# Graph layer: normalised nodes, edge MLP, per-destination maximum and residual

A Trainium2 kernel in raw Bass, and a series of changes to it. Each change is traced through the code, then its result is given.

The kernel normalises node features into `h_sb`, stores them in `h_dram`, and splits the 400,000 edges into four lanes of 100,000, walked in 101 pairs of blocks. GpSimd gathers source rows by indirect DMA for all pairs but the last four, TensorE looks the remaining source rows up with one-hot matmuls and runs the two-layer MLP, and ScalarE applies the Relu. VectorE keeps running maxima over edges of equal destination, and SP stores them to `run_max`. GpSimd then gathers the row of each node's last edge, VectorE adds bias and residual, and a short closing step repairs the three nodes at the lane boundaries. Everything is raw engine code ordered by explicit semaphores, 16 per DMA and mostly 1 per compute instruction.

## The inputs

The reference program's inputs, by name, type and shape:

~~~text
x: float32 [12500, 32]
src: int32 [400000]
dst: int32 [400000]
edge_attr_32: float32 [400000, 32]
L0_gnn_W1: float32 [96, 64]
L0_gnn_b1: float32 [64]
L0_gnn_W2: float32 [64, 32]
L0_gnn_b2: float32 [32]
~~~

## The kernel

This version passes the check below. Parts that the changes do not touch are left out, as marked.

~~~python
from contextlib import ExitStack
import concourse.bass as bass
from concourse import mybir
F32, F32R, BF16 = mybir.dt.float32, mybir.dt.float32r, mybir.dt.bfloat16
I16, I32, U32 = mybir.dt.int16, mybir.dt.int32, mybir.dt.uint32
ALU = mybir.AluOpType
ACT = mybir.ActivationFunctionType
AX_X = mybir.AxisListType.X
N, E, F, HID = 12500, 400000, 32, 64
EPS = 1e-5
P = 128
D = 16
BIG = 1.5e38
A = 4
LANES = P // A
R = 16
BLK = LANES * R
AHEAD = 7
EARLY = 6
IX_AT = 4
LANE = E // A
STARTS = [a * LANE for a in range(A)]
PICKS = 4
GATHERS = R - PICKS
GATHERED = GATHERS * LANES
PICKED = PICKS * LANES
MINIS = 4
MINI = 2 * PICKED
SHORT_GATHERED = LANES
SHORT = BLK + SHORT_GATHERED + PICKED
SHORT_AT = (LANE - MINIS * MINI - SHORT) // (2 * BLK)
PAIRS = SHORT_AT + 1 + MINIS
assert LANES == F == 32 and E == A * LANE and SHORT_AT * 2 * BLK + SHORT + MINIS * MINI == LANE and SHORT_AT % 2 == 0
TURNS = -(-(SHORT_AT + 1) // AHEAD)
DOUBLE_TURNS = TURNS // 2
RING_PAIRS = TURNS * AHEAD
assert TURNS % 2 == 0 and DOUBLE_TURNS > 2 and RING_PAIRS - 2 == SHORT_AT and RING_PAIRS < PAIRS
def tail_start(j):
    return SHORT_AT * 2 * BLK + (j > SHORT_AT) * (SHORT + (j - SHORT_AT - 1) * MINI)
def tail_edges(j):
    return SHORT if j == SHORT_AT else MINI
def tail_lanes(j):
    return tail_edges(j) // (2 * R)
def columns_of(j):
    return [BLK, BLK] if j < SHORT_AT else [BLK, SHORT - BLK] if j == SHORT_AT else [MINI]
def moved_up_to(j):
    return D * (j // 2 + 1) if j < SHORT_AT else D * (SHORT_AT // 2 + A * ((j - SHORT_AT) // 2 + 1))
assert all(tail_lanes(j) * 2 * R == tail_edges(j) for j in range(SHORT_AT, PAIRS))
WIDE = A * PICKED
PARTS = 2
BURST = 2
SLACK = 6
BURSTS = 2 * GATHERS // BURST
assert GATHERS % BURST == 0
assert BURSTS * BURST == 2 * GATHERS
FOLD = 4
SIDES = 2
FOLD_BITS, SIDE_BITS = FOLD.bit_length() - 1, SIDES.bit_length() - 1
WIDE_TILES = N // (SIDES * FOLD * P)
IN_WIDE = WIDE_TILES * SIDES * FOLD * P
LEFT = N - IN_WIDE
FOLD_TILES = -(-LEFT // (FOLD * P))
TILES = WIDE_TILES + FOLD_TILES
UNITS = WIDE_TILES * SIDES + FOLD_TILES
assert FOLD_TILES == 1 and LEFT % FOLD == 0 and FOLD == 1 << FOLD_BITS and SIDES == 1 << SIDE_BITS and FOLD * F == P and WIDE <= 512
CHUNK = [4, 3, 3, 3]
BY_DVE = [2, 0, 1, 1]
BY_ACT = [n - d for n, d in zip(CHUNK, BY_DVE)]
CHUNKS = len(CHUNK)
CHUNK_AT = [sum(CHUNK[:c]) for c in range(CHUNKS)]
ACT_AT = [sum(BY_ACT[:c]) for c in range(CHUNKS)]
ACT_ALL = sum(BY_ACT)
DVE_AT = [sum(d > 0 for d in BY_DVE[:c]) for c in range(CHUNKS)]
DVE_ALL = sum(d > 0 for d in BY_DVE)
RING = 2
RING_AT = [0, CHUNK[0], 0, CHUNK[0]]
RING_TILES = CHUNK[0] + CHUNK[1]
MASKS = 2
assert BURSTS < TILES and sum(CHUNK) == TILES and CHUNKS % RING == 0 and CHUNK[2] <= CHUNK[0] and CHUNK[3] <= CHUNK[1] and min(BY_ACT) > 0
NJ = -(-N // P)
NP = P * NJ
HB = 7
NHB = NJ // HB
QUAD = LANES * NJ
GROUP = LANES * HB
LAST_GROUP = N - (A - 1) * QUAD - (NHB - 1) * GROUP
FULL_Q, PART_K = LAST_GROUP // HB, LAST_GROUP % HB
FILL = GROUP - LAST_GROUP
assert HB * NHB == NJ and NHB % 2 == 0 and 0 < LAST_GROUP < GROUP and PART_K > 0
LEVELS = [(0, NHB - 3), (NHB - 3, NHB - 2), (NHB - 2, NHB - 1)]
SLOT_GROUPS = 2 * GATHERS // HB
PIECE = 112
SEARCH = 640
HALF = SEARCH // 2
BP, BT = 125, 5
BLOCKS = E // SEARCH
BE = BT * SEARCH
assert BP * BT == BLOCKS and BLOCKS * SEARCH == E
LOOK_UP = RING_TILES * 2 * WIDE + max(BY_ACT) * WIDE + 2 * GATHERED
GAP = NJ * F + 2 * UNITS * P + 2 * HALF - LOOK_UP
assert GAP > 0 and UNITS * PARTS * P >= (SEARCH + BE) * 3 // 2
RAW = 2 * GATHERS
RAW_PAIRS = 2
RAW_NORM = [3, 7]
CUT, CUT_BANKS = 512, 3
CUTS = -(-BE // CUT)
STAGED_FIRST = CUT_BANKS
TABLE_AT = [17, 18, 19, 22, 23, 24, 29]
CUT_UNITS = CUT // P
assert len(TABLE_AT) == CUTS == -(-UNITS // CUT_UNITS) and PARTS == 2
SQUARE_AT, STD_AT, WRITE_AT = 4, 6, 8
ZCOL = 1000
ZDMAS = E * F // (P * ZCOL)
CLEARS_IN_FLIGHT = 3
assert ZDMAS * P * ZCOL == E * F
LOW_TURNS = 5
LOW_ROWS = LOW_TURNS * P * ZCOL // F
assert LOW_ROWS * F == LOW_TURNS * P * ZCOL and LOW_ROWS < LANE
def cut(b):
    return slice(b * CUT, min((b + 1) * CUT, BE))
def cut_units(b):
    return slice(b * CUT_UNITS, min((b + 1) * CUT_UNITS, UNITS))
def wait(eng, sem, v):
    if not isinstance(v, int) or v > 0:
        eng.wait_ge(sem, v)
def build(nc, x, src, dst, edge_attr, W1, b1, W2, b2, out):
    ctx = ExitStack()
    with ctx:
        def sb(name, shape, dt=F32):
            return ctx.enter_context(nc.sbuf_tensor(name, shape, dt))
        def bank(name):
            return ctx.enter_context(nc.psum_tensor(name, [P, 512], F32))
        def sem(name):
            return ctx.enter_context(nc.semaphore(name))
        def dram(name, shape, dt=F32):
            return nc.dram_tensor(name, shape, dt, kind="Internal").ap()
# ... lines 137 to 142 left out
        with ExitStack() as set_up:
            x_sb = set_up.enter_context(nc.sbuf_tensor("x_sb", [P, NJ, F], F32))
            work = set_up.enter_context(nc.sbuf_tensor("work", [P, 2 * UNITS * P], F32))
            signs = set_up.enter_context(nc.sbuf_tensor("signs", [P, 2, 2, HALF], BF16))
            dst_i = set_up.enter_context(nc.sbuf_tensor("dst_i", [P, SEARCH + BE], I32))[0:BP]
            mask = set_up.enter_context(nc.sbuf_tensor("mask", [P, SEARCH + BE], BF16))[0:BP, 0:BE]
        with ExitStack() as look_ups:
            onehot = look_ups.enter_context(nc.sbuf_tensor("onehot", [P, RING_TILES, 2, WIDE], F32R))
            distance = look_ups.enter_context(nc.sbuf_tensor("distance", [P, max(BY_ACT), 2 * WIDE], BF16))
            src_t = look_ups.enter_context(nc.sbuf_tensor("src_t", [P, 2, GATHERED], F32))
            look_ups.enter_context(nc.sbuf_tensor("gap", [P, GAP], F32))
            table = look_ups.enter_context(nc.sbuf_tensor("table", [P, UNITS, PARTS, P], F32R))
        with ExitStack() as end:
            x_again = end.enter_context(nc.sbuf_tensor("x_again", [P, NJ, F], F32))
            out_sb = end.enter_context(nc.sbuf_tensor("out_sb", [P, NJ, F], F32))
        ctx.enter_context(nc.sbuf_tensor("kept", [P, LOOK_UP + GAP + UNITS * PARTS * P], F32))
# ... lines 159 to 173 left out
        B = A - 1
# ... lines 175 to 215 left out
        ps_layers = ctx.enter_context(nc.psum_tensor("ps_layers", [P, A, 512], F32))
# ... lines 217 to 222 left out
        FB = 2 * HB
# ... lines 224 to 229 left out
        rows_cleared = [sem(f"rows_cleared{c}") for c in range(CLEARS_IN_FLIGHT)]
        low_row_written, start_rows_read, start_rows_written = sem("low_row_written"), sem("start_rows_read"), sem("start_rows_written")
        packed_made, starts_wrapped = sem("packed_made"), sem("starts_wrapped")
        level_step, level_made, level_loaded, need_step, need_made = sem("level_step"), sem("level_made"), sem("level_loaded"), sem("need_step"), sem("need_made")
        bounds_loaded, bound_step, bound_x_read, bound_out_read = sem("bounds_loaded"), sem("bound_step"), sem("bound_x_read"), sem("bound_out_read")
        fixed_made, fixed_written, pairs_stored = sem("fixed_made"), sem("fixed_written"), sem("pairs_stored")
        maxima_cleared = sem("maxima_cleared")
        zeros_made, low_made, numbers_made = sem("zeros_made"), sem("low_made"), sem("numbers_made")
        ln_step, std_made, h_made, early_ix_loaded = sem("ln_step"), sem("std_made"), sem("h_made"), sem("early_ix_loaded")
        node_ready, mask_step, rise_step = sem("node_ready"), sem("mask_step"), sem("rise_step")
        before_staged, rise_cut, hi_made, lo_made = sem("before_staged"), sem("rise_cut"), sem("hi_made"), sem("lo_made")
        edge_staged, table_staged, table_cut = sem("edge_staged"), sem("table_staged"), sem("table_cut")
        ends_ready, steps_made, searched, counted = sem("ends_ready"), sem("steps_made"), sem("searched"), sem("counted")
# ... lines 243 to 246 left out
        def by_slot(name):
            return [sem(f"{name}{s}") for s in range(2)]
# ... lines 249 to 261 left out
        max_gathered, out_written = [sem(f"max_gathered{hb}") for hb in range(NHB)], sem("out_written")
        def chunk(a):
            return slice(a * LANES, (a + 1) * LANES)
        def row_view(t):
            return bass.AP(t.tensor, 0, [[LANE * F, A], [2 * R * F, LANES], [2 * BLK * F, SHORT_AT], [1, 2 * R * F]])
        def tail_rows(t, a, j):
            return bass.AP(t.tensor, (STARTS[a] + tail_start(j)) * F, [[2 * R * F, tail_lanes(j)], [1, 2 * R * F]])
        def tail_chunk(a, j):
            return slice(a * LANES, a * LANES + tail_lanes(j))
# ... lines 271 to 274 left out
        def tail_mask(j):
            return bass.AP(mask_dram.tensor, tail_start(j), [[LANE, A], [0, LANES], [1, tail_edges(j)]])
# ... lines 277 to 279 left out
        picks_in = picks[:, :, :, :, :].rearrange("p s k g w -> p s (k g w)")
        def by_group(t, a, groups):
            return bass.AP(t.tensor, (a * QUAD + groups.start * GROUP) * F, [[HB * F, LANES], [GROUP * F, groups.stop - groups.start], [1, HB * F]])
        def grouped(t, a, groups):
            return t[chunk(a), groups.start * HB:groups.stop * HB, :].rearrange("p (g k) f -> p g (k f)", k=HB)
        last_at = ((A - 1) * QUAD + (NHB - 1) * GROUP) * F
        last_p, last_j = (A - 1) * LANES, (NHB - 1) * HB
        def last_full(t):
            return bass.AP(t.tensor, last_at, [[HB * F, FULL_Q], [1, HB * F]])
        def last_part(t):
            return bass.AP(t.tensor, last_at + FULL_Q * HB * F, [[PART_K * F, 1], [1, PART_K * F]])
        dst_rows = dst.rearrange("(p e) -> p e", p=BP)
        dst_before = bass.AP(dst.tensor, BE - SEARCH, [[BE, BP - 1], [1, SEARCH]])
        mask_rows_out = mask_dram.rearrange("(p e) -> p e", p=BP)
        X_LOADS = A + 4
        OUT_STORES = A * NHB + 1
        def by_rows(t, r):
            return t.rearrange("p (l r) -> p r l", r=r)
        def of_half(t, h):
            return by_rows(t.rearrange("p g e -> p (g e)"), 2 * R)[:, h * R:(h + 1) * R, :]
        def all_cleared(eng):
            for c in range(CLEARS_IN_FLIGHT):
                eng.wait_ge(rows_cleared[c], D * len(range(c, ZDMAS, CLEARS_IN_FLIGHT)))
        def search_passed(n):
            return (n - BURSTS) * BURST * 7 // 16 - 3
        def used_up_to(j, c):
            return j * TILES + (CHUNK_AT[c] if c >= 0 else CHUNK_AT[c + CHUNKS] - TILES)
        def inner(hb, shift=0):
            return slice(hb * HB + shift, (hb + 1) * HB - 1 + shift)
        def edge_columns(t):
            return t[:, :].rearrange("p (g k) -> p g k", k=HB)[:, :, HB - 1]
        def final_rows(hb):
            slot = (RING_PAIRS - 1 + hb // SLOT_GROUPS) % AHEAD
            at = hb % SLOT_GROUPS * HB
            return src_in[:, slot, :, :, :].rearrange("p g r f -> p (g r) f")[:, at:at + HB, :]
        block_ = ctx.enter_context(nc.Block())
        @block_.sync
        def _(sp):
            cleared = first_rows[0:E, :].rearrange("n f -> (n f)").rearrange("(z p c) -> z p c", p=P, c=ZCOL)
            def clear(z0, z1):
                for z in range(z0, z1):
                    wait(sp, rows_cleared[z % CLEARS_IN_FLIGHT], D * (z // CLEARS_IN_FLIGHT))
                    sp.dma_start(cleared[z], zeros[:, :]).then_inc(rows_cleared[z % CLEARS_IN_FLIGHT], D)
            def load_indices(j, half, loaded, last=False):
                blocks = 2 * AHEAD - 3 if last else 2 * AHEAD
                for a in range(A):
                    sp.dma_start(src_ix[chunk(a), half, :, :, :].rearrange("l s g r -> l (s g) r")[:, 0:blocks],
                                 ix_view[a][:, bass.ds(j * 2, blocks)]).then_inc(loaded, D)
                    if last:
                        sp.dma_start(src_ix[chunk(a), half, AHEAD - 2, 1, 0:1], short_ix_view[a], allow_slow_non_contiguous=True).then_inc(loaded, D)
            def load_edges(j, slot, tail=False):
                if tail:
                    for a in range(A):
                        sp.dma_start(ea_rows[tail_chunk(a, j), slot], tail_rows(edge_attr, a, j)).then_inc(ea_loaded[slot], D)
                else:
                    sp.dma_start(ea_rows[:, slot:slot + 1], ea_view[:, :, bass.ds(j, 1)]).then_inc(ea_loaded[slot], D)
            def load_first(j, slot, tail=False):
                if tail:
                    for a in range(A):
                        sp.dma_start(first_rows_in[tail_chunk(a, j), slot], tail_rows(first_rows, a, j)).then_inc(first_loaded[slot], D)
                else:
                    sp.dma_start(first_rows_in[:, slot:slot + 1], first_view[:, :, bass.ds(j, 1)]).then_inc(first_loaded[slot], D)
            def load_mask(j, slot, tail=False):
                if tail:
                    sp.dma_start(mask_rows_in[:, slot, 0:tail_edges(j)], tail_mask(j)).then_inc(mask_loaded[slot], D)
                else:
                    sp.dma_start(mask_rows_in[:, slot:slot + 1], mask_view[:, :, bass.ds(j, 1)]).then_inc(mask_loaded[slot], D)
            def load_picks(j, slot):
                sp.dma_start(picks_in[:, slot:slot + 1], picks_view[:, bass.ds(j, 1)]).then_inc(picks_loaded[slot], D)
# ... lines 349 to 365 left out
            for a in range(A):
                sp.dma_start(pick_i[0:SHORT_AT, :, a, :], bass.AP(src.tensor, STARTS[a] + GATHERED, [[2 * BLK, SHORT_AT], [BLK, 2], [1, PICKED]])).then_inc(picks_read, D)
            for g, at in enumerate((GATHERED, BLK + SHORT_GATHERED)):
                sp.dma_start(pick_i[SHORT_AT:SHORT_AT + 1, g, :, :],
                             bass.AP(src.tensor, tail_start(SHORT_AT) + at, [[LANE, 1], [LANE, A], [1, PICKED]])).then_inc(picks_read, D)
            sp.dma_start(pick_i[SHORT_AT + 1:PAIRS, :, :, :],
                         bass.AP(src.tensor, tail_start(SHORT_AT + 1), [[MINI, MINIS], [PICKED, 2], [LANE, A], [1, PICKED]])).then_inc(picks_read, D)
            for a in range(A):
                sp.dma_start(w_src[chunk(a), :], W1[0:F, :]).then_inc(weights_loaded, D)
                sp.dma_start(w_dst[chunk(a), :], W1[F:2 * F, :]).then_inc(weights_loaded, D)
                sp.dma_start(w_edge[chunk(a), :], W1[2 * F:3 * F, :]).then_inc(weights_loaded, D)
            for g in range(2):
                sp.dma_start(w_out[g * HID:(g + 1) * HID, :], W2).then_inc(weights_loaded, D)
# ... lines 379 to 394 left out
            sp.wait_ge(low_made, 1)
            sp.dma_start(run_max[E:E + 1, :], low_row[:, :]).then_inc(low_row_written, D)
            clear(28, 60)
            sp.wait_ge(picks_written, D)
            for j in range(2):
                load_picks(j, j)
            clear(60, ZDMAS)
            load_indices(AHEAD, 1, ix_loaded[1])
            for a in range(A):
                unset = run_max[STARTS[a] + LANE - LOW_ROWS:STARTS[a] + LANE, :].rearrange("n f -> (n f)")
                sp.dma_start(unset.rearrange("(p z c) -> p z c", p=P, c=ZCOL),
                             zeros[:, :].unsqueeze(1).broadcast_to([P, LOW_TURNS, ZCOL])).then_inc(maxima_cleared, D)
            all_cleared(sp)
            sp.wait_ge(start_rows_read, D)
            for a in range(A):
                sp.dma_start(first_rows[STARTS[a]:STARTS[a] + 1, :], start_rows[a:a + 1, :]).then_inc(start_rows_written, D)
            sp.wait_ge(mask_written, 2 * D)
            for j in range(2):
# ... lines 413 to 415 left out
            for j in range(2):
                load_edges(j, j)
            sp.wait_ge(packed_made, NHB + 1)
            for a in range(A):
                q = (a + 1) * LANES - 1
                sp.dma_start(wrapped[a * LANES:q, :], starts_packed[a * LANES + 1:q + 1, :]).then_inc(starts_wrapped, D)
                sp.dma_start(wrapped[q:q + 1, 0:NHB - 1], starts_packed[a * LANES:a * LANES + 1, 1:NHB]).then_inc(starts_wrapped, D)
                if a < A - 1:
                    sp.dma_start(wrapped[q:q + 1, NHB - 1:NHB], starts_packed[q + 1:q + 2, 0:1]).then_inc(starts_wrapped, D)
            sp.wait_ge(maxima_cleared, A * D)
            sp.wait_ge(rows_scattered, D * NJ)
            sp.sem_inc(loads_begun, 1)
            for j in range(2):
                load_first(j, j)
            sp.wait_ge(rows_masked, MASKS)
            sp.sem_inc(loads_begun, 1)
            load_picks(2, 0)
            sp.wait_ge(level_made, len(LEVELS))
            sp.dma_start(level_row[:, :], level[:, :]).then_inc(level_loaded, D)
            def store(j, slot, settled=True, tail=False):
                sp.wait_ge(max_turned, j * 2 + 2)
                sp.sem_inc(loads_begun, 1)
                if settled:
                    sp.sem_inc(pairs_stored, 1)
                if tail:
                    for a in range(A):
                        sp.dma_start(tail_rows(run_max, a, j), max_rows[tail_chunk(a, j), slot]).then_inc(max_stored[slot], D)
                else:
                    sp.dma_start(max_view[:, :, bass.ds(j, 1)], max_rows[:, slot:slot + 1]).then_inc(max_stored[slot], D)
            def feed(j, k, turn, settled=True, loads=True, picks=True, indices=True, end=False, tail_load=False, tail_store=False, last_indices=False):
                slot = k % 2
                if loads:
# ... lines 448 to 478 left out
                feed(j, k, turn, loads=j + 2 < PAIRS, picks=j + 3 < PAIRS, indices=j + 2 * AHEAD - IX_AT < RING_PAIRS, end=j == PAIRS - 2,
                     tail_load=j + 2 >= SHORT_AT, tail_store=j >= SHORT_AT, last_indices=j + 3 * AHEAD - IX_AT == RING_PAIRS)
            for j in range(PAIRS - 2, PAIRS):
                sp.wait_ge(max_stored[j % 2], moved_up_to(j))
                sp.sem_inc(pairs_stored, 1)
            sp.dma_start(carry[:, :, :], bass.AP(run_max.tensor, (LANE - 1) * F, [[0, B], [LANE * F, B], [1, F]])).then_inc(carry_loaded, D)
            for hb in range(NHB):
                sp.wait_ge(out_made, hb + 1)
                group = slice(hb, hb + 1)
                for a in range(A - (hb == NHB - 1)):
                    sp.dma_start(by_group(out, a, group), grouped(out_sb, a, group)).then_inc(out_written, D)
            sp.dma_start(last_full(out), out_sb[last_p:last_p + FULL_Q, last_j:NJ, :]).then_inc(out_written, D)
            sp.dma_start(last_part(out), out_sb[last_p + FULL_Q:last_p + FULL_Q + 1, last_j:last_j + PART_K, :]).then_inc(out_written, D)
            sp.wait_ge(out_written, D * OUT_STORES)
            sp.wait_ge(fixed_written, D)
        @block_.gpsimd
        def _(pool):
            pool.memset(zeros[:, :], 0.0).then_inc(zeros_made, 1)
            pool.iota(node_i[:, :], pattern=[[GROUP, NHB], [1, HB]], base=0, channel_multiplier=HB).then_inc(numbers_made, 1)
            pool.iota(node_row_i, pattern=[[1, HB], [QUAD, A], [HB, LANES]], base=0, channel_multiplier=0).then_inc(numbers_made, 1)
            pool.iota(column_i[:, :], pattern=[[P, TILES]], base=0, channel_multiplier=1).then_inc(numbers_made, 1)
            pool.memset(low_row[:, :], -BIG).then_inc(low_made, 1)
            def gather_row(half, slot, g, r, rows=h_dram):
                pool.indirect_dma_start(
                    out=src_in[:, slot, g, r, :], out_offset=None, in_=rows[:, :],
                    in_offset=bass.IndirectOffsetOnAxis(ap=src_ix[:, half, slot, g, r:r + 1], axis=0),
                ).then_inc(src_gathered[slot][g], D)
            def gather_burst(half, slot, b, rows=h_dram):
                for n in range(b * BURST, (b + 1) * BURST):
                    gather_row(half, slot, n // GATHERS, n % GATHERS, rows)
            def gather_early(slot):
                for b in range(BURSTS):
                    if slot:
                        wait(pool, searched, search_passed(slot * BURSTS + b))
                    gather_burst(0, slot, b, x if slot < RAW_PAIRS else h_dram)
            def gather_pair(half, slot, tiles_before, short=False):
                for b in range(BURSTS // 2 + 1 if short else BURSTS):
                    pool.wait_ge(tiles_used, tiles_before + b)
                    pool.sem_inc(gathers_begun, 1)
                    if short and b == BURSTS // 2:
                        gather_row(half, slot, 1, 0)
                    else:
                        gather_burst(half, slot, b)
            def gather_turn(turn, half, loads, last=False):
                pool.wait_ge(ix_loaded[half], loads * (A * D))
                pool.sem_inc(gathers_begun, 1)
                for slot in range(AHEAD - last):
                    pool.wait_ge(src_turned, turn * (2 * AHEAD) + (slot * 2 + 2 - 2 * AHEAD))
                    pool.sem_inc(gathers_begun, 1)
                    gather_pair(half, slot, turn * (AHEAD * TILES) + (slot + 2 - AHEAD) * TILES - SLACK, last and slot == AHEAD - 2)
            pool.wait_ge(early_ix_loaded, A * D)
            for j in range(RAW_PAIRS):
                gather_early(j)
            pool.wait_ge(bounds_loaded, 2 * D)
            pool.indirect_dma_start(out=bound_x[:, :], out_offset=None, in_=x[:, :],
                                    in_offset=bass.IndirectOffsetOnAxis(ap=bound_ix[:, 0:1], axis=0)).then_inc(bound_x_read, D)
            pool.wait_ge(starts_loaded, D * A)
            pool.wait_ge(h_written, A * D)
            pool.indirect_dma_start(out=start_rows[:, :], out_offset=None, in_=h_dram[:, :],
                                    in_offset=bass.IndirectOffsetOnAxis(ap=start_ix[:, 0:1], axis=0)).then_inc(start_rows_read, D)
            for j in range(RAW_PAIRS, EARLY):
                gather_early(j)
            def scatter_column(j):
                pool.indirect_dma_start(
                    out=first_rows[:, :], out_offset=bass.IndirectOffsetOnAxis(ap=scatter_ix[:, j:j + 1], axis=0),
                    in_=h_sb[:, j, :], in_offset=None,
                ).then_inc(rows_scattered, D)
            pool.wait_ge(start_rows_written, A * D)
            all_cleared(pool)
            for hb in range(NHB):
                pool.wait_ge(scatter_staged, hb + 1)
                pool.sem_inc(gathers_begun, 1)
                for j in range(hb * HB, (hb + 1) * HB - 1):
                    scatter_column(j)
            pool.wait_ge(scatter_staged, NHB + 1)
            pool.sem_inc(gathers_begun, 1)
            for hb in range(NHB):
# ... lines 556 to 567 left out
            def gather_maxima(hb):
                if hb % SLOT_GROUPS == 0:
                    pool.wait_ge(src_turned, 2 * (RING_PAIRS - AHEAD + hb // SLOT_GROUPS))
                    pool.sem_inc(gathers_begun, 1)
                for k in range(HB):
                    j = hb * HB + k
                    pool.indirect_dma_start(
                        out=final_rows(hb)[:, k, :], out_offset=None, in_=run_max[:, :],
                        in_offset=bass.IndirectOffsetOnAxis(ap=gather_ix[:, j:j + 1], axis=0),
                    ).then_inc(max_gathered[hb], D)
# ... lines 578 to 581 left out
                for hb in range(lo, hi):
                    gather_maxima(hb)
            pool.wait_ge(pairs_stored, PAIRS)
            pool.sem_inc(gathers_begun, 1)
            for hb in range(LEVELS[-1][1], NHB):
                gather_maxima(hb)
            pool.wait_ge(out_written, D * OUT_STORES)
            pool.sem_inc(gathers_begun, 1)
            pool.indirect_dma_start(out=bound_out[:, :], out_offset=None, in_=out[:, :],
                                    in_offset=bass.IndirectOffsetOnAxis(ap=bound_ix[:, 0:1], axis=0)).then_inc(bound_out_read, D)
            pool.wait_ge(fixed_made, 1)
            pool.indirect_dma_start(out=out[:, :], out_offset=bass.IndirectOffsetOnAxis(ap=bound_ix[:, 0:1], axis=0),
                                    in_=fixed[:, :], in_offset=None).then_inc(fixed_written, D)
        @block_.scalar
        def _(act):
            act.dma_start(dst_i[0:PIECE, SEARCH:SEARCH + BE], dst_rows[0:PIECE]).then_inc(dst_loaded, D)
            act.dma_start(dst_i[PIECE:BP, SEARCH:SEARCH + BE], dst_rows[PIECE:BP]).then_inc(dst_loaded, D)
            for a in range(A):
                act.dma_start(start_ix[a:a + 1, :], dst[STARTS[a]:STARTS[a] + 1].rearrange("(o e) -> o e", o=1).bitcast(U32)).then_inc(starts_loaded, D)
            act.dma_start(bound_ix[:, :], bass.AP(dst.tensor, LANE - 1, [[LANE, B], [1, 1]]).bitcast(U32),
                          allow_slow_non_contiguous=True).then_inc(bounds_loaded, D)
            act.dma_start(bound_i[:, :], bass.AP(dst.tensor, LANE - 1, [[0, B], [LANE, B]]), allow_slow_non_contiguous=True).then_inc(bounds_loaded, D)
            def stage_edge(b):
                wait(act, mask_step, b - (CUT_BANKS - 1))
                at = cut(b)
                nc.scalar.copy(ps_cut[b % CUT_BANKS][0:BP, 0:at.stop - at.start],
                               dst_i[:, SEARCH - 1 + at.start:SEARCH - 1 + at.stop]).then_inc(edge_staged, 1)
            def stage_table(b):
                act.wait_ge(mask_step, CUTS)
                act.wait_ge(table_loaded, 2 * D)
                wait(act, table_cut, b - (CUT_BANKS - 1))
                at = cut_units(b)
                n = at.stop - at.start
                nc.scalar.copy(ps_cut[b % CUT_BANKS][:, 0:n * P].rearrange("p (t f) -> p t f", f=P), table_f[:, at, :]).then_inc(table_staged, 1)
# ... lines 616 to 620 left out
                nc.scalar.copy(ps_cut[b % CUT_BANKS][0:BP, 0:at.stop - at.start], dst_i[:, at]).then_inc(before_staged, 1)
            for t in range(BT):
                act.wait_ge(rise_cut, -(-(t + 1) * SEARCH // CUT))
                nc.scalar.copy(rise_hi[:, t, 0:SEARCH], rise[:, t * SEARCH:(t + 1) * SEARCH]).then_inc(hi_made, 1)
            for b in range(STAGED_FIRST):
                stage_edge(b)
            act.wait_ge(node_ready, A + 1)
            for j in range(NJ):
                if j == SQUARE_AT:
                    act.wait_ge(table_padded, 1)
                    act.wait_ge(ln_step, 3)
                    nc.scalar.activation(squared, centred, ACT.Square).then_inc(ln_step, 1)
                if j == STD_AT:
                    act.wait_ge(ln_step, 7)
                    nc.scalar.activation(std[:, :], var[:, :], ACT.Sqrt).then_inc(std_made, 1)
                if j == WRITE_AT:
                    act.wait_ge(h_made, 1)
                    for a in range(A):
                        act.dma_start(by_group(h_dram, a, slice(0, NHB)), grouped(h_sb, a, slice(0, NHB))).then_inc(h_written, D)
                for r in range(RAW_PAIRS):
                    if j == (RAW_NORM[r] + 2) * HB:
# ... lines 642 to 653 left out
            act.wait_ge(weights_loaded, D * (3 * A + 5))
            def relu_pair(j, mini=False):
                wait(act, v_summed, j)
                rows, columns = (slice(0, HID), slice(0, MINI)) if mini else (slice(0, P), slice(0, BLK))
                for a in range(A):
                    act.wait_ge(hid_summed, j * A + (a + 1))
                    nc.scalar.activation(hid[rows, a, columns], ps_hid[a][rows, columns], ACT.Relu, bias=b1_col[rows, 0:1]).then_inc(hid_made, 1)
            def one_hot(j, slot, c):
# ... lines 662 to 669 left out
                for k in range(BY_ACT[c]):
                    act.wait_ge(distance_made, n + (k + 1))
                    nc.scalar.activation(onehot[:, RING_AT[c] + BY_DVE[c] + k, :, :].rearrange("p g w -> p (g w)"),
                                         distance[:, k, :], ACT.Relu, bias=1.0, scale=-1.0).then_inc(act_onehot_made, 1)
            def pair(j, slot, turn, next_again=True, after_next=True, mini=False):
                relu_pair(j, mini)
                if next_again:
                    for c in range(2, CHUNKS):
                        one_hot(j + 2, slot, c)
                if after_next:
                    act.wait_ge(picks_loaded[1 - slot], turn * D + (2 + slot) * D)
                    one_hot(j + 3, 1 - slot, 0)
                    one_hot(j + 3, 1 - slot, 1)
# ... lines 683 to 701 left out
            for b, bank_ in enumerate(ps_floor):
                if b < A:
                    act.wait_ge(hid_made, A * PAIRS)
                if b == A:
                    act.wait_ge(max_scanned, 2 * PAIRS)
                nc.scalar.copy(bank_, h_sb[:, b * FB:(b + 1) * FB, :]).then_inc(floors_begun, 1)
        @block_.tensor
        def _(pe):
            for j in range(NJ):
                hb, k = j // HB, j % HB
                if k == 0 and hb:
                    pe.wait_ge(steps_made, (hb + 1) * BT)
                wait(pe, counted, j * 2 - 2)
# ... lines 715 to 731 left out
            def look_up(j, slot, c):
# ... lines 733 to 736 left out
                for t in range(CHUNK[c]):
# ... lines 738 to 747 left out
                    mm.then_inc(tiles_used, 1)
            def layer_one(j, slot, ahead=True, short=False):
                wait(pe, max_scanned, j * 2)
                pe.wait_ge(onehot_made, j * DVE_ALL + (2 * DVE_ALL + 1 if ahead else (PAIRS - j) * DVE_ALL))
# ... lines 752 to 774 left out
            def layer_one_mini(j, slot, ahead, last=False):
# ... lines 776 to 782 left out
                for a in range(A):
                    nc.tensor.matmul(ps_hid[a][0:HID, 0:MINI], w_dst[chunk(a), :], dst_t[chunk(a), slot, 0, 0:MINI], start=False, stop=False)
                pe.wait_ge(rows_masked, j * MASKS + MASKS)
                for a in range(A):
                    for g in range(2):
                        mm = nc.tensor.matmul(ps_hid[a][0:HID, g * PICKED:(g + 1) * PICKED], w_src[:, :],
                                              picked_rows[:, slot, g, a * PICKED:(a + 1) * PICKED], start=False, stop=g == 1)
                    mm.then_inc(hid_summed, 1)
            def layer_two_mini(j, v, looked_up=False):
                if looked_up:
                    pe.wait_ge(rows_masked, PAIRS * MASKS)
                pe.wait_ge(hid_made, j * A + A)
                pe.sem_inc(layers_begun, 1)
                for a in range(A):
                    mm = nc.tensor.matmul(v[0][chunk(a), 0:MINI], w_out[0:HID, :], hid[0:HID, a, 0:MINI], start=True, stop=True)
                mm.then_inc(v_summed, 1)
            def layer_two(j, v=ps_v):
                pe.wait_ge(hid_made, j * A + A)
                pe.sem_inc(layers_begun, 1)
                for g in range(2):
                    for a in range(A):
                        mm = nc.tensor.matmul(v[g][chunk(a), :], w_out[g * HID:(g + 1) * HID, :], hid[g * HID:(g + 1) * HID, a, :],
                                              start=True, stop=True)
                mm.then_inc(v_summed, 1)
            def pair(j, slot, short=False, mini=False):
                if mini:
                    layer_one_mini(j, slot, True)
# ... lines 810 to 832 left out
        def _(dve):
            V = nc.vector
            V.memset(dst_i[0:1, 0:SEARCH], 0).then_inc(rise_step, 1)
            V.memset(rise_hi[:, :, SEARCH:SEARCH + 1], 1.0).then_inc(rise_step, 1)
            V.memset(wrapped[:, NHB - 1:NHB], float(E)).then_inc(packed_made, 1)
            V.memset(dst_t[:, 1, 1, BLK - 1:BLK], 0.0).then_inc(ends_set, 1)
            V.memset(max_t[:, 1, BLK - 1:BLK], -BIG).then_inc(ends_set, 1)
            V.memset(table_f[:, UNITS - 1, :], 0.0).then_inc(table_padded, 1)
            dve.wait_ge(numbers_made, 3)
            for a in range(A):
                V.tensor_scalar(node[chunk(a), :], node_i[chunk(a), :], float(a * (QUAD - GROUP)), None, ALU.add).then_inc(node_ready, 1)
            V.tensor_copy(column[:, :], column_i[:, :]).then_inc(table_step, 1)
            V.tensor_scalar(below_column[:, :], column_i[:, :], -1.0, None, ALU.mult).then_inc(table_step, 1)
            for q in range(FOLD):
                for side in range(SIDES):
                    V.memset(fold[q * F:(q + 1) * F, side:side + 1], float(side * FOLD + q)).then_inc(table_step, 1)
            dve.wait_ge(node_ready, A)
            V.tensor_scalar(below_node[:, :], node[:, :], -0.5, None, ALU.add).then_inc(node_ready, 1)
            V.tensor_copy(node_row[:, :], node_row_i).then_inc(ends_ready, 1)
            dve.wait_ge(dst_loaded, 4 * D)
            V.tensor_copy(ends[:, :], dst_i[:, 0:BE].rearrange("p (t e) -> p t e", e=SEARCH)[:, :, SEARCH - 1]).then_inc(ends_ready, 1)
            dve.wait_ge(ends_ready, 2)
            V.memset(ends[0:1, 0:1], -1.0).then_inc(ends_ready, 1)
            dve.wait_ge(ends_ready, 3)
            def shift_ends(hb):
                V.tensor_scalar(ends_by[:, hb, :], ends[:, :], float(-hb * GROUP), None, ALU.add).then_inc(ends_ready, 1)
            def make_steps(hb):
                wait(dve, searched, (hb - 1) * HB)
                for t in range(BT):
                    V.tensor_scalar(step[:, hb % 2, t, :], node_row[:, :], ends_by[:, hb, t:t + 1], None, ALU.is_gt).then_inc(steps_made, 1)
            shift_ends(0)
            for b in range(CUTS):
# ... lines 865 to 873 left out
            for hb in range(1, NHB):
                shift_ends(hb)
            dve.wait_ge(ends_ready, 3 + NHB)
            make_steps(1)
            def same_dst(b):
                dve.wait_ge(edge_staged, b + 1)
                at = cut(b)
                V.tensor_tensor(mask[:, at], dst_i[:, SEARCH + at.start:SEARCH + at.stop], ps_cut[b % CUT_BANKS][0:BP, 0:at.stop - at.start],
                                ALU.is_equal).then_inc(mask_step, 1)
            for b in range(STAGED_FIRST):
                same_dst(b)
            dve.wait_ge(x_loaded, X_LOADS * D)
            V.tensor_reduce(mean[:, :], x_sb[:, :, :], AX_X, ALU.add).then_inc(ln_step, 1)
            dve.wait_ge(ln_step, 1)
            V.tensor_scalar(ps_mean, mean[:, :], 1.0 / F, None, ALU.mult).then_inc(ln_step, 1)
            dve.wait_ge(ln_step, 2)
            dve.wait_ge(ends_ready, 1)
# ... lines 891 to 926 left out
            def rest_of_table(b):
                dve.wait_ge(table_staged, b + 1)
                at = cut_units(b)
                n = at.stop - at.start
                V.tensor_tensor(table_f[:, at, :], ps_cut[b % CUT_BANKS][:, 0:n * P].rearrange("p (t f) -> p t f", f=P), table[:, at, 0, :],
                                ALU.subtract).then_inc(table_cut, 1)
# ... lines 933 to 975 left out
            def raw_rows(r):
                return src_in[:, r, :, :, :].rearrange("p g r f -> p (g r) f")
            def by_row(t):
                return t[:, :].unsqueeze(2).broadcast_to([P, RAW, F])
# ... lines 980 to 996 left out
            def scale_raw(r):
                n = 8 * r
                dve.wait_ge(raw_std_made, r + 1)
                V.reciprocal(raw_rstd[:, :], raw_std[:, :]).then_inc(raw_step, 1)
                dve.wait_ge(raw_step, n + 7)
                V.scalar_tensor_tensor(out=raw_rows(r), in0=raw_centred, scalar=0.0, in1=by_row(raw_rstd), op0=ALU.max, op1=ALU.mult).then_inc(raw_step, 1)
# ... lines 1003 to 1012 left out
            def one_hot(j, slot, c):
                wait(dve, tiles_used, used_up_to(j, c - (RING - 1)))
                for t in range(BY_DVE[c]):
                    compared = V.scalar_tensor_tensor(out=onehot[:, RING_AT[c] + t, :, :].rearrange("p g w -> p (g w)"),
                                                      in0=picks[:, slot, 0, :, :].rearrange("p g w -> p (g w)"),
                                                      scalar=column[:, CHUNK_AT[c] + t:CHUNK_AT[c] + t + 1],
                                                      in1=ps_hid[3][:, 0:1].broadcast_to([P, 2 * WIDE]), op0=ALU.is_equal, op1=ALU.bypass)
                compared.then_inc(onehot_made, 1)
            def find_side(j, slot):
                wait(dve, rows_masked, j * MASKS)
                V.scalar_tensor_tensor(out=of_side[:, :, :].rearrange("p g w -> p (g w)"), in0=picks[:, slot, 1, :, :].rearrange("p g w -> p (g w)"),
                                       scalar=fold[:, 0:1], in1=ps_hid[3][:, 0:1].broadcast_to([P, 2 * WIDE]),
                                       op0=ALU.is_equal, op1=ALU.bypass).then_inc(side_found, 1)
# ... lines 1026 to 1046 left out
            def turn_edges(j, slot, loaded):
                wait(dve, hid_summed, j * A - A)
                dve.wait_ge(ea_loaded[slot], loaded)
                for h in range(2):
                    V.transpose(of_half(ea_t[:, slot, :, :], h), ea_in[:, slot, h, :, :]).then_inc(ea_turned, 1)
# ... lines 1052 to 1208 left out
            for b, bank_ in enumerate(ps_floor):
                dve.wait_ge(floors_begun, b + 1)
                for hb in range(2 * b, 2 * b + 2):
                    cols = slice(hb * HB, (hb + 1) * HB)
                    got = final_rows(hb)
                    dve.wait_ge(max_gathered[hb], D * HB)
                    V.tensor_tensor(got, got, ps_b2.unsqueeze(1).broadcast_to([P, HB, F]), ALU.add).then_inc(out_step, 1)
                    dve.wait_ge(out_step, 2 * hb + 1)
                    V.tensor_tensor(got, got, bank_[:, (hb % 2) * HB:(hb % 2 + 1) * HB, :], ALU.max).then_inc(out_step, 1)
                    dve.wait_ge(out_step, 2 * hb + 2)
                    V.tensor_tensor(out_sb[:, cols, :], got, x_again[:, cols, :], ALU.add).then_inc(out_made, 1)
            n = 4
            dve.wait_ge(bound_step, n)
            dve.wait_ge(carry_loaded, D)
            V.tensor_scalar(fixed[:, :], carry[:, 0, :], same_node[:, 0:1], None, ALU.min).then_inc(bound_step, 1)
            for a in range(1, B):
                n += 1
                dve.wait_ge(bound_step, n)
                V.scalar_tensor_tensor(out=fixed[:, :], in0=carry[:, a, :], scalar=same_node[:, a:a + 1], in1=fixed[:, :],
                                       op0=ALU.min, op1=ALU.max).then_inc(bound_step, 1)
            n += 1
            dve.wait_ge(bound_step, n)
            V.tensor_tensor(fixed[:, :], fixed[:, :], b2_row[0:B, :], ALU.add).then_inc(bound_step, 1)
            n += 1
            dve.wait_ge(bound_step, n)
            dve.wait_ge(bound_x_read, D)
            V.tensor_tensor(fixed[:, :], fixed[:, :], bound_x[:, :], ALU.add).then_inc(bound_step, 1)
            n += 1
            dve.wait_ge(bound_step, n)
            dve.wait_ge(bound_out_read, D)
            V.tensor_tensor(fixed[:, :], fixed[:, :], bound_out[:, :], ALU.max).then_inc(fixed_made, 1)
_INS = ['x', 'src', 'dst', 'edge_attr_32', 'L0_gnn_W1', 'L0_gnn_b1', 'L0_gnn_W2', 'L0_gnn_b2']
_OUTS = [((N, F), 'float32')]
def kernel(**inputs):
    import numpy as _np
    import concourse.bacc as _bacc
# ... lines 1245 to 1248 left out
    for name in _INS:
        a = _np.ascontiguousarray(inputs[name])
        arrays[f"in_{name}_dram"] = a
        args.append(nc.dram_tensor(f"in_{name}_dram", a.shape, _mybir.dt.from_np(a.dtype), kind="ExternalInput").ap())
    for i, (shape, dtype) in enumerate(_OUTS):
        dt = _mybir.dt.from_np(_np.dtype(dtype))
        args.append(nc.dram_tensor(f"out_{i}_dram", shape, dt, kind="ExternalOutput").ap())
# ... lines 1256 to 1260 left out
~~~

## The check

Each version is built for the chip and then run in the instruction-level simulator with its race detector on. The run must end, and the outputs must be finite and agree with the reference within bounds. A version can fail by a data race (a PSUM bank conflict among them), a semaphore race, a deadlock, NaN or inf, wrong values, a read of memory that it has not written, or a refusal by the build. The simulator fills memory that was never written with NaN and refuses most reads of bytes that still belong to an earlier tile.

## Change 1, to the kernel above

~~~diff
--- before.py
+++ after.py
@@ -292,7 +292,8 @@
         dst_before = bass.AP(dst.tensor, BE - SEARCH, [[BE, BP - 1], [1, SEARCH]])
         mask_rows_out = mask_dram.rearrange("(p e) -> p e", p=BP)
         X_LOADS = A + 4
-        OUT_STORES = A * NHB + 1
+        OUT_BATCHES = [slice(hb, hb + 2) for hb in range(0, NHB - 2, 2)] + [slice(hb, hb + 1) for hb in range(NHB - 2, NHB)]
+        OUT_STORES = A * len(OUT_BATCHES) + 1
         def by_rows(t, r):
             return t.rearrange("p (l r) -> p r l", r=r)
         def of_half(t, h):
@@ -430,6 +431,10 @@
             sp.wait_ge(rows_masked, MASKS)
             sp.sem_inc(loads_begun, 1)
             load_picks(2, 0)
+            sp.wait_ge(bounds_loaded, 2 * D)
+            for n in range(B):
+                at_bound = sp.value_load(bound_i[0:1, n:n + 1], min_val=0, max_val=N - 1)
+                sp.dma_start(bound_x[n:n + 1, :], x[bass.ds(at_bound, 1), :]).then_inc(bound_x_read, D)
             sp.wait_ge(level_made, len(LEVELS))
             sp.dma_start(level_row[:, :], level[:, :]).then_inc(level_loaded, D)
             def store(j, slot, settled=True, tail=False):
@@ -482,15 +487,18 @@
                 sp.wait_ge(max_stored[j % 2], moved_up_to(j))
                 sp.sem_inc(pairs_stored, 1)
             sp.dma_start(carry[:, :, :], bass.AP(run_max.tensor, (LANE - 1) * F, [[0, B], [LANE * F, B], [1, F]])).then_inc(carry_loaded, D)
-            for hb in range(NHB):
-                sp.wait_ge(out_made, hb + 1)
-                group = slice(hb, hb + 1)
-                for a in range(A - (hb == NHB - 1)):
-                    sp.dma_start(by_group(out, a, group), grouped(out_sb, a, group)).then_inc(out_written, D)
-            sp.dma_start(last_full(out), out_sb[last_p:last_p + FULL_Q, last_j:NJ, :]).then_inc(out_written, D)
-            sp.dma_start(last_part(out), out_sb[last_p + FULL_Q:last_p + FULL_Q + 1, last_j:last_j + PART_K, :]).then_inc(out_written, D)
+            for groups in OUT_BATCHES:
+                sp.wait_ge(out_made, groups.stop)
+                for a in range(A // 2):
+                    sp.dma_start(by_group(out, a, groups), grouped(out_sb, a, groups)).then_inc(out_written, D)
+            bounds = [sp.value_load(bound_i[0:1, n:n + 1], min_val=0, max_val=N - 1) for n in range(B)]
             sp.wait_ge(out_written, D * OUT_STORES)
-            sp.wait_ge(fixed_written, D)
+            for n in range(B):
+                sp.dma_start(bound_out[n:n + 1, :], out[bass.ds(bounds[n], 1), :]).then_inc(bound_out_read, D)
+            sp.wait_ge(fixed_made, 1)
+            for n in range(B):
+                sp.dma_start(out[bass.ds(bounds[n], 1), :], fixed[n:n + 1, :]).then_inc(fixed_written, D)
+            sp.wait_ge(fixed_written, B * D)
         @block_.gpsimd
         def _(pool):
             pool.memset(zeros[:, :], 0.0).then_inc(zeros_made, 1)
@@ -529,9 +537,6 @@
             pool.wait_ge(early_ix_loaded, A * D)
             for j in range(RAW_PAIRS):
                 gather_early(j)
-            pool.wait_ge(bounds_loaded, 2 * D)
-            pool.indirect_dma_start(out=bound_x[:, :], out_offset=None, in_=x[:, :],
-                                    in_offset=bass.IndirectOffsetOnAxis(ap=bound_ix[:, 0:1], axis=0)).then_inc(bound_x_read, D)
             pool.wait_ge(starts_loaded, D * A)
             pool.wait_ge(h_written, A * D)
             pool.indirect_dma_start(out=start_rows[:, :], out_offset=None, in_=h_dram[:, :],
@@ -585,13 +590,6 @@
             pool.sem_inc(gathers_begun, 1)
             for hb in range(LEVELS[-1][1], NHB):
                 gather_maxima(hb)
-            pool.wait_ge(out_written, D * OUT_STORES)
-            pool.sem_inc(gathers_begun, 1)
-            pool.indirect_dma_start(out=bound_out[:, :], out_offset=None, in_=out[:, :],
-                                    in_offset=bass.IndirectOffsetOnAxis(ap=bound_ix[:, 0:1], axis=0)).then_inc(bound_out_read, D)
-            pool.wait_ge(fixed_made, 1)
-            pool.indirect_dma_start(out=out[:, :], out_offset=bass.IndirectOffsetOnAxis(ap=bound_ix[:, 0:1], axis=0),
-                                    in_=fixed[:, :], in_offset=None).then_inc(fixed_written, D)
         @block_.scalar
         def _(act):
             act.dma_start(dst_i[0:PIECE, SEARCH:SEARCH + BE], dst_rows[0:PIECE]).then_inc(dst_loaded, D)
@@ -705,6 +703,12 @@
                 if b == A:
                     act.wait_ge(max_scanned, 2 * PAIRS)
                 nc.scalar.copy(bank_, h_sb[:, b * FB:(b + 1) * FB, :]).then_inc(floors_begun, 1)
+            for groups in OUT_BATCHES:
+                act.wait_ge(out_made, groups.stop)
+                for a in range(A // 2, A - (groups.stop == NHB)):
+                    act.dma_start(by_group(out, a, groups), grouped(out_sb, a, groups)).then_inc(out_written, D)
+            act.dma_start(last_full(out), out_sb[last_p:last_p + FULL_Q, last_j:NJ, :]).then_inc(out_written, D)
+            act.dma_start(last_part(out), out_sb[last_p + FULL_Q:last_p + FULL_Q + 1, last_j:last_j + PART_K, :]).then_inc(out_written, D)
         @block_.tensor
         def _(pe):
             for j in range(NJ):
@@ -1235,7 +1239,7 @@
             V.tensor_tensor(fixed[:, :], fixed[:, :], bound_x[:, :], ALU.add).then_inc(bound_step, 1)
             n += 1
             dve.wait_ge(bound_step, n)
-            dve.wait_ge(bound_out_read, D)
+            dve.wait_ge(bound_out_read, B * D)
             V.tensor_tensor(fixed[:, :], fixed[:, :], bound_out[:, :], ALU.max).then_inc(fixed_made, 1)
 _INS = ['x', 'src', 'dst', 'edge_attr_32', 'L0_gnn_W1', 'L0_gnn_b1', 'L0_gnn_W2', 'L0_gnn_b2']
 _OUTS = [((N, F), 'float32')]
~~~

The change batches the output stores over the SP and ScalarE queues and replaces GpSimd's indirect DMAs for the boundary rows with SP DMAs at loaded row numbers. Two things are to be checked: whether `out_written` reaches `D * OUT_STORES` only after every store to `out`, and whether all `B` rows of `bound_x` have landed when VectorE's `bound_x_read` wait passes.

`OUT_BATCHES` has six slices of two groups and two of one, eight in all, so `OUT_STORES` is 4·8 + 1 = 33. SP issues two stores per batch, 16. ScalarE issues two for seven batches and one for the last, 15, then `last_full` and `last_part`. The sum is 33, so `out_written` reaches 528 only when every store has landed.

For `bound_x`, B = A − 1 = 3. SP now issues three DMAs, `bound_x[n:n + 1, :]`, each adding 16 to `bound_x_read`: 48 in total. VectorE still has `dve.wait_ge(bound_x_read, D)`, which asks for 16, and the next `tensor_tensor` reads all three partitions. The increment of the first DMA satisfies the wait, and so does the state after the third; the count does not say which rows are in.

The wait alone does not ask for the second and third rows: a semaphore race.

Verdict: it fails with a semaphore race.

Result: the version failed with a semaphore race.

~~~text
SemaphoreRace: DVE (I-13232) waits for semaphore $123 bound_x_read >= 16, which can be met by SP (I-360) (incremented it to 16) and also by SP (I-388) (incremented it to 48): on hardware the wait may pass after either.
~~~

## Change 2, to the kernel above

~~~diff
--- before.py
+++ after.py
@@ -292,7 +292,8 @@
         dst_before = bass.AP(dst.tensor, BE - SEARCH, [[BE, BP - 1], [1, SEARCH]])
         mask_rows_out = mask_dram.rearrange("(p e) -> p e", p=BP)
         X_LOADS = A + 4
-        OUT_STORES = A * NHB + 1
+        OUT_BATCHES = [slice(hb, hb + 2) for hb in range(0, NHB - 2, 2)] + [slice(hb, hb + 1) for hb in range(NHB - 2, NHB)]
+        OUT_STORES = A * len(OUT_BATCHES) + 1
         def by_rows(t, r):
             return t.rearrange("p (l r) -> p r l", r=r)
         def of_half(t, h):
@@ -430,6 +431,10 @@
             sp.wait_ge(rows_masked, MASKS)
             sp.sem_inc(loads_begun, 1)
             load_picks(2, 0)
+            sp.wait_ge(bounds_loaded, 2 * D)
+            for n in range(B):
+                at_bound = sp.value_load(bound_i[0:1, n:n + 1], min_val=0, max_val=N - 1)
+                sp.dma_start(bound_x[n:n + 1, :], x[bass.ds(at_bound, 1), :]).then_inc(bound_x_read, D)
             sp.wait_ge(level_made, len(LEVELS))
             sp.dma_start(level_row[:, :], level[:, :]).then_inc(level_loaded, D)
             def store(j, slot, settled=True, tail=False):
@@ -482,15 +487,18 @@
                 sp.wait_ge(max_stored[j % 2], moved_up_to(j))
                 sp.sem_inc(pairs_stored, 1)
             sp.dma_start(carry[:, :, :], bass.AP(run_max.tensor, (LANE - 1) * F, [[0, B], [LANE * F, B], [1, F]])).then_inc(carry_loaded, D)
-            for hb in range(NHB):
-                sp.wait_ge(out_made, hb + 1)
-                group = slice(hb, hb + 1)
-                for a in range(A - (hb == NHB - 1)):
-                    sp.dma_start(by_group(out, a, group), grouped(out_sb, a, group)).then_inc(out_written, D)
-            sp.dma_start(last_full(out), out_sb[last_p:last_p + FULL_Q, last_j:NJ, :]).then_inc(out_written, D)
-            sp.dma_start(last_part(out), out_sb[last_p + FULL_Q:last_p + FULL_Q + 1, last_j:last_j + PART_K, :]).then_inc(out_written, D)
+            for groups in OUT_BATCHES:
+                sp.wait_ge(out_made, groups.stop)
+                for a in range(A // 2):
+                    sp.dma_start(by_group(out, a, groups), grouped(out_sb, a, groups)).then_inc(out_written, D)
+            bounds = [sp.value_load(bound_i[0:1, n:n + 1], min_val=0, max_val=N - 1) for n in range(B)]
             sp.wait_ge(out_written, D * OUT_STORES)
-            sp.wait_ge(fixed_written, D)
+            for n in range(B):
+                sp.dma_start(bound_out[n:n + 1, :], out[bass.ds(bounds[n], 1), :]).then_inc(bound_out_read, D)
+            sp.wait_ge(fixed_made, 1)
+            for n in range(B):
+                sp.dma_start(out[bass.ds(bounds[n], 1), :], fixed[n:n + 1, :]).then_inc(fixed_written, D)
+            sp.wait_ge(fixed_written, B * D)
         @block_.gpsimd
         def _(pool):
             pool.memset(zeros[:, :], 0.0).then_inc(zeros_made, 1)
@@ -529,9 +537,6 @@
             pool.wait_ge(early_ix_loaded, A * D)
             for j in range(RAW_PAIRS):
                 gather_early(j)
-            pool.wait_ge(bounds_loaded, 2 * D)
-            pool.indirect_dma_start(out=bound_x[:, :], out_offset=None, in_=x[:, :],
-                                    in_offset=bass.IndirectOffsetOnAxis(ap=bound_ix[:, 0:1], axis=0)).then_inc(bound_x_read, D)
             pool.wait_ge(starts_loaded, D * A)
             pool.wait_ge(h_written, A * D)
             pool.indirect_dma_start(out=start_rows[:, :], out_offset=None, in_=h_dram[:, :],
@@ -705,6 +710,12 @@
                 if b == A:
                     act.wait_ge(max_scanned, 2 * PAIRS)
                 nc.scalar.copy(bank_, h_sb[:, b * FB:(b + 1) * FB, :]).then_inc(floors_begun, 1)
+            for groups in OUT_BATCHES:
+                act.wait_ge(out_made, groups.stop)
+                for a in range(A // 2, A - (groups.stop == NHB)):
+                    act.dma_start(by_group(out, a, groups), grouped(out_sb, a, groups)).then_inc(out_written, D)
+            act.dma_start(last_full(out), out_sb[last_p:last_p + FULL_Q, last_j:NJ, :]).then_inc(out_written, D)
+            act.dma_start(last_part(out), out_sb[last_p + FULL_Q:last_p + FULL_Q + 1, last_j:last_j + PART_K, :]).then_inc(out_written, D)
         @block_.tensor
         def _(pe):
             for j in range(NJ):
@@ -1231,11 +1242,11 @@
             V.tensor_tensor(fixed[:, :], fixed[:, :], b2_row[0:B, :], ALU.add).then_inc(bound_step, 1)
             n += 1
             dve.wait_ge(bound_step, n)
-            dve.wait_ge(bound_x_read, D)
+            dve.wait_ge(bound_x_read, B * D)
             V.tensor_tensor(fixed[:, :], fixed[:, :], bound_x[:, :], ALU.add).then_inc(bound_step, 1)
             n += 1
             dve.wait_ge(bound_step, n)
-            dve.wait_ge(bound_out_read, D)
+            dve.wait_ge(bound_out_read, B * D)
             V.tensor_tensor(fixed[:, :], fixed[:, :], bound_out[:, :], ALU.max).then_inc(fixed_made, 1)
 _INS = ['x', 'src', 'dst', 'edge_attr_32', 'L0_gnn_W1', 'L0_gnn_b1', 'L0_gnn_W2', 'L0_gnn_b2']
 _OUTS = [((N, F), 'float32')]
~~~

The change batches output stores over two queues, moves the `bound_x` read to SP, and adds SP DMAs for `bound_out` and `fixed` while GpSimd's remain. Two things are to be checked: whether `bound_out_read` at `B * D` means every write to `bound_out` has landed, and whether all writes of `fixed` into `out` are ordered against other accesses to those rows.

Four DMAs add to `bound_out_read`. SP's loop `for n in range(B)` issues three, worth 48, and GpSimd's kept `pool.indirect_dma_start(out=bound_out[:, :], ...` adds 16, for 64. VectorE waits for `B * D` = 48, which a mixture of the two sources can supply.

Both sources write partitions 0–2 of `bound_out`. SP begins after `sp.wait_ge(out_written, D * OUT_STORES)` and Pool after `pool.wait_ge(out_written, D * OUT_STORES)`, the same 33·16 = 528. Neither then waits on `bound_out_read`. One uses SP's queue and the other Pool's, and the Trainium skill's DMA page leaves a completion-semaphore wait as the only order between two DMAs. The two writes to the same rows are unordered: a data race.

The writes of `fixed` into `out` repeat the fault: SP's three and Pool's one target the same rows, both released by `fixed_made`, and SP's final wait counts 48 of 64. They come later, since VectorE raises `fixed_made` only after reading `bound_out`, so the collision on `bound_out` is met first.

Verdict: it fails with a data race.

Result: the version failed with a data race.

~~~text
RaceCondition: Single-core race (core 0)
WRITE(bound_out) without proper synchronization with prior op WRITE(bound_out) that updates bound_out_read to 16, but this WRITE only waited on bound_out_read >= 0. Both are SDMA packets (numbered per (queue, engine) ring, over the whole run, in the order their producers registered them): prior is packets on HWDGE queue of SP (qSPDynamicHW) engines 0 (#798 on engine 0); current is packets on SWDGE queue 0 (qPoolDynamic) engines 4,5,6 (#2514 on engine 0): different DMA queues, and nothing but a waited semaphore orders packets across queues. Remedy: wait the earlier DMA's semaphore before issuin [cut]
[cut]
~~~

## Change 3, to the kernel above

~~~diff
--- before.py
+++ after.py
@@ -422,7 +422,6 @@
                 sp.dma_start(wrapped[q:q + 1, 0:NHB - 1], starts_packed[a * LANES:a * LANES + 1, 1:NHB]).then_inc(starts_wrapped, D)
                 if a < A - 1:
                     sp.dma_start(wrapped[q:q + 1, NHB - 1:NHB], starts_packed[q + 1:q + 2, 0:1]).then_inc(starts_wrapped, D)
-            sp.wait_ge(maxima_cleared, A * D)
             sp.wait_ge(rows_scattered, D * NJ)
             sp.sem_inc(loads_begun, 1)
             for j in range(2):
~~~

The change deletes SP's wait on `maxima_cleared`, leaving in place the DMAs that zero the last `LOW_ROWS` rows of each lane of `run_max`. Two things are to be checked: whether those zeroing DMAs are ordered before `store` writes the same rows, and whether they are ordered before `gather_maxima` and the `carry` load read `run_max`.

The zeroing starts at lane row 100,000 − 20,000 = 80,000. A pair covers 1024 rows, so pair 78 is the first whose `store` touches it. The zeroing DMAs have 128 as slowest dimension and use all 16 engines of SP's queue. `load_indices(AHEAD, 1, ix_loaded[1])`, just before, covers pairs 7–13; later index loads follow the zeroing on that queue, 32 lanes each, again on 16 engines. The Trainium skill's DMA page says rings are consumed in order and a semaphore increment lands after every earlier write of its engine. So Pool's `pool.wait_ge(ix_loaded[half], loads * (A * D))` for such a load implies landed zeros. `store` of pair 78 waits for `max_turned` at 158, and its maxima derive from rows gathered through those indices.

`gather_maxima` first waits for `src_turned` at 2·91 = 182, 91 pairs in, long after Pool passed such waits. The `carry` load follows `max_stored` waits of 896 and 960, every store of both slots, and the stores from pair 78 on came after the zeros.

Verdict: it passes the check.

Result: the version passed the check.
